# A change to a kernel

A Trainium2 kernel in Tile. Each change is traced through the code before it is run; then its result is given, and at the end why.

## The inputs

The reference program's inputs, by name, type and shape:

~~~text
L0_attn_hidden_states: float32 [8, 512, 256]
L0_attn_Wq: float32 [256, 256]
L0_attn_Wk: float32 [256, 256]
L0_attn_Wv: float32 [256, 256]
L0_attn_Wb: float32 [4, 256]
L0_attn_conv_q: float32 [256, 4]
L0_attn_conv_k: float32 [256, 4]
L0_attn_conv_v: float32 [256, 4]
L0_attn_fir_s: float32 [4, 64, 3]
L0_attn_fir_m: float32 [4, 64, 15]
L0_attn_fir_l: float32 [4, 64, 63]
L0_attn_gate_w: float32 [4, 5, 256]
L0_attn_gate_b: float32 [4, 5]
L0_attn_log_temp: float32 [4, 1]
L0_attn_eps_param: float32 [4, 1]
L0_attn_norm_w: float32 [64]
L0_attn_Wo: float32 [256, 256]
L0_ffn_weight: float32 [256, 256]
L0_ffn_aux_weight1: float32 [256, 256]
L0_ffn_aux_weight2: float32 [256, 256]
L0_ffn_bias: float32 [256]
L1_attn_Wq: float32 [256, 1024]
L1_attn_bq: float32 [1024]
L1_attn_Wkv: float32 [256, 256]
L1_attn_bkv: float32 [256]
L1_attn_Wo: float32 [1024, 256]
L1_ffn_Wr: float32 [48, 256]
L1_ffn_W1: float32 [48, 4, 256, 256]
L1_ffn_b1: float32 [48, 4, 256]
L1_ffn_W2: float32 [48, 4, 256, 64]
L1_ffn_b2: float32 [48, 4, 64]
L2_attn_Wq: float32 [256, 256]
L2_attn_Wk: float32 [256, 256]
L2_attn_Wv: float32 [256, 256]
L2_attn_Wo: float32 [256, 256]
L2_attn_q_scale: float32 [16]
L2_attn_k_scale: float32 [16]
L2_ffn_w_gate: int32 [768, 256]
L2_ffn_w_up: int32 [768, 256]
L2_ffn_w_down: int32 [256, 768]
L3_attn_W_in: float32 [1024, 256]
L3_attn_W_conv: float32 [512, 1, 4]
L3_attn_b_conv: float32 [512]
L3_attn_W_xproj: float32 [48, 512]
L3_attn_W_dt: float32 [512, 16]
L3_attn_b_dt: float32 [512]
L3_attn_A_log: float32 [512, 16]
L3_attn_D: float32 [512]
L3_attn_W_out: float32 [256, 512]
L3_ffn_w_router: float32 [256, 8]
L3_ffn_w1: float32 [8, 256, 512]
L3_ffn_w3: float32 [8, 256, 512]
L3_ffn_w2: float32 [8, 512, 256]
L3_ffn_ws1: float32 [256, 512]
L3_ffn_ws3: float32 [256, 512]
L3_ffn_ws2: float32 [512, 256]
~~~

## The kernel

This version passes the check below. Parts that the changes do not touch are left out, as marked.

~~~python
import math
from contextlib import ExitStack, contextmanager
from itertools import chain
import concourse.bass as bass
import concourse.tile as tile
from concourse import mybir
from concourse._compat import with_exitstack
F32 = mybir.dt.float32
I32 = mybir.dt.int32
U32 = mybir.dt.uint32
U8 = mybir.dt.uint8
AF = mybir.ActivationFunctionType
# ... lines 13 to 16 left out
P = 128
NB = 8
L = 512
NT = 4
# ... lines 21 to 33 left out
class Kern:
    def __init__(self, ctx, tc, i):
# ... lines 36 to 38 left out
        self.xpool = ctx.enter_context(tc.tile_pool(name="xres", bufs=1))
        self.wpool = ctx.enter_context(tc.tile_pool(name="wts", bufs=1))
        self.small = ctx.enter_context(tc.tile_pool(name="small", bufs=3))
        self.dram = ctx.enter_context(tc.tile_pool(name="dram", bufs=1, space=DRAM))
        self.C = self.const.tile([P, 384], F32, name="C")
        nc.sync.dma_start(out=self.C, in_=i["consts"][:, 0:384])
        self.ident = self.C[:, C_ID:C_ID + 128]
# ... lines 46 to 49 left out
        self.XA = self.xpool.tile([P, NB, NT, D], F32, name="X")
        self.X = [self.XA[:, b] for b in range(NB)]
# ... lines 52 to 72 left out
        for _ in range(3):
# ... lines 74 to 77 left out
    def stats(self, tiles, tag):
# ... lines 79 to 81 left out
        for n, t in enumerate(tiles):
# ... lines 83 to 109 left out
    def norm_T(self, b, pool, psum, ptag, xn=None, dst=None):
# ... lines 111 to 114 left out
        for k in range(2):
            ps = psum.tile([P, L], F32, tag=ptag, name=f"pxT{b}_{k}")
            for n in range(NT):
                nc.tensor.transpose(
                    ps[:, n * P:(n + 1) * P], xn[:, n, k * P:(k + 1) * P], self.ident)
# ... lines 120 to 132 left out
    def add_norm(self, b, ys, pool, tag="yn", halves=(), parts=1):
# ... lines 134 to 138 left out
        for n, ps in enumerate(halves):
# ... lines 140 to 149 left out
    def project_out(self, b, chunks, psum, ptag, pool, tag="yn", leave=False, parts=1):
        nc = self.nc
        ys, halves = [], []
        for half in range(2):
            ps = psum.tile([P, 2, D], F32, tag=ptag, name=f"py{b}_{half}")
            for j in range(2):
                n = 2 * half + j
                for c, (lhsT, rhs) in enumerate(chunks):
# ... lines 158 to 160 left out
                ys.append(ps[:, j, :])
            halves.append(ps)
# ... lines 163 to 175 left out
    K.nc.sync.dma_start(out=w[0:1, 1536:1792], in_=K.i["l0f_b"])
# ... lines 177 to 181 left out
    K.nc.sync.dma_start(out=w[:, 2560:3072], in_=K.i["l1_pe"])
    K.nc.sync.dma_start(out=w[:, 3072:3081], in_=K.i["l1_b"])
    K.nc.sync.dma_start(out=w[0:1, 3088:3216], in_=K.i["l1_bv"])
# ... lines 185 to 189 left out
    K.nc.sync.dma_start(out=w[:, 96:480], in_=K.i["l1f_b1"])
# ... lines 191 to 195 left out
    K.nc.sync.dma_start(out=w[:, 1536:1568], in_=K.i["l2_row"].partition_broadcast(P))
# ... lines 197 to 212 left out
    K.nc.sync.dma_start(out=w[0:16, 3456:3968], in_=K.i["l3_wdt"])
# ... lines 214 to 218 left out
    K.nc.sync.dma_start(out=w[:, 16:24], in_=K.i["consts"][:, C_IOTA:C_IOTA + 8])
def l0_attn(K):
    nc, tc = K.nc, K.tc
    w = K.W["l0_attn"]
    W = w[:, 0:2 * A_END].rearrange("p (k n) -> p k n", k=2)
    row = w[:, 2304:2332]
    H, J, G = 4, 8, 32
    HALF = NB // 2
    with ExitStack() as es:
# ... lines 228 to 233 left out
        fd = dram("fd", G, 3 * 192 * 8)
# ... lines 235 to 237 left out
        q_d, k_d, v_d = (dram(c, NB * P, 1024) for c in "qkv")
        g_d = dram("g", NB * 32, 64)
        pq_d = dram("pq", NB * H, L)
        t_d, tt_d = dram("t", NB * 32, 4096), dram("tt", NB * 32, 4096)
        f_d = dram("f", NB * J, D * 64)
        def window(t, offset, *ap):
            a = t[0:1, 0:1]
            return bass.AP(tensor=a.tensor, offset=a.offset + offset, ap=[list(x) for x in ap])
        wo = w[:, 2400:2912].rearrange("p (k n) -> p k n", k=2)
        for k in range(2):
            nc.vector.tensor_scalar(
                wo[:, k, :], W[:, k, A_O:A_O + D], W[:, k, A_NW:A_NW + 1], None, ALU.mult)
        lg = w[:, 2912:2976].rearrange("p (k n) -> p k n", k=2)
        nc.vector.memset(lg[:, :, 24:32], 0.0)
        nc.vector.tensor_copy(lg[:, :, 0:24], W[:, :, A_BG:A_BG + 24])
        sel = w[:, 2976:3104].rearrange("p (c n) -> p c n", c=4)
        nc.vector.memset(sel, 0.0)
        for r in range(2):
            half = slice(64 * r, 64 * r + 64)
            for c in range(4):
                nc.vector.memset(sel[half, c, 24 + 2 * c + r:25 + 2 * c + r], 1.0)
        itemp = cst.tile([P, H], F32, name="itemp")
        nc.scalar.activation(itemp, row[:, 20:24], AF.Exp, scale=-1.0)
        epsc = cst.tile([P, H], F32, name="epsc")
        nc.vector.tensor_scalar(epsc, row[:, 24:28], 0.0, 0.2, ALU.max, ALU.min)
        c1 = cst.tile([P, H], F32, name="c1")
        nc.vector.tensor_scalar(c1, epsc, -5.0, 1.0, ALU.mult, ALU.add)
        SSK = cst.tile([P, NB, NT, H], F32, name="SSK")
        def inverse(g):
            flat = K.XA[:, HALF * g:HALF * g + HALF].rearrange("p b n d -> p (b n d)")
            T = flat.rearrange("p (i j) -> p i j", i=64)
            nc.sync.dma_start(out=flat, in_=s_d[g * P:(g + 1) * P, :])
            gb = pin.tile([P, 64], F32, tag="gb", name=f"gb{g}")
            nc.sync.dma_start(
                out=gb, in_=window(g_d, g * P * 64, (64, P), (1, 64)))
            gn = pin.tile([P, 64], F32, tag="gn", name=f"gn{g}")
            nc.vector.tensor_scalar(gn, gb, -1.0, None, ALU.mult)
            yield
            def blocks(t, at, *ap):
                return bass.AP(tensor=t.tensor, offset=t.offset + at,
                               ap=[list(t.ap[0])] + [list(x) for x in ap])
            both = blocks(flat, 0, (2080, 2), (64, 32), (1, 32))
            nc.vector.tensor_tensor(
                both, both, blocks(gn, 0, (32, 2), (1, 32), (0, 32)), ALU.mult)
            yield
            for j in range(1, 31):
                r = 31 - j
                tmp = pin.tile([P, 512], F32, tag="tmp", name=f"tmp{g}_{j}")
                tmp = tmp[:, 0:2 * r * j].rearrange("p (q a b) -> p q a b", q=2, a=r)
                low = blocks(flat, 64 * (j + 1), (2080, 2), (64, r), (1, j))
                nc.vector.tensor_tensor(
                    tmp, blocks(flat, 64 * (j + 1) + j, (2080, 2), (64, r), (0, j)),
                    blocks(flat, 64 * j, (2080, 2), (0, r), (1, j)), ALU.mult)
                nc.vector.tensor_tensor(low, low, tmp, ALU.add)
                if j % 2:
                    yield
            nc.vector.tensor_tensor(
                both, both, blocks(gb, 0, (32, 2), (0, 32), (1, 32)), ALU.mult)
            yield True
            nc.gpsimd.affine_select(
# ... lines 298 to 303 stand in the diff
                nc.scalar.copy(tt, T[:, :, 16 * q:16 * q + 16].rearrange("p i j -> p j i"))
                nc.scalar.dma_start(
                    out=tt_d[g * P:(g + 1) * P, 1024 * q:1024 * q + 1024],
                    in_=tt.rearrange("p i j -> p (i j)"))
                yield
        @contextmanager
        def behind():
            with ExitStack() as stack:
                traced = nc.cur_bb.bb.instructions
                for e in (mybir.EngineType.SP, mybir.EngineType.DVE,
                          mybir.EngineType.Activation, mybir.EngineType.Pool):
                    stack.enter_context(tc.issue_after(
                        next(x for x in reversed(traced) if x.engine == e)))
                yield
        def strengths(g, p):
            rw = p.tile([32, 2, 4, 64], F32, tag="rws", name=f"rws{g}")
            for m, at in enumerate((0, 28)):
# ... lines 321 to 326 stand in the diff
            den = rw[:, 1].rearrange("p h t -> p (h t)")
# ... lines 328 to 333 stand in the diff
                    in_=bt[J * b:J * b + J, :])
        TTs = [K.XA[:, 2 * i:2 * i + 2].rearrange("p b n d -> p (b n d)").rearrange(
            "p (n h t) -> p n h t", n=NT, h=H) for i in range(2)]
        def load_tt(b):
            TT = TTs[b if b < 2 else 2 + b % 3]
            if b < 2:
                nc.gpsimd.memset(TT[64:128, :, :, 0:64], 0.0)
            nc.gpsimd.memset(TT[0:64, :, :, 64:128], 0.0)
            for r in range(2):
                half = slice(64 * r, 64 * r + 64)
                nc.sync.dma_start(
                    out=TT[half, :, :, half].rearrange("p n h t -> p (n h) t"),
                    in_=window(tt_d, (b * 32 + r * 16) * 4096,
                               (64, 64), (4096, NT * H), (1, 64)))
# ... lines 348 to 353 stand in the diff
                prw = pool(ef, "pr", 2, space=PSUM)
                zero = p1.tile([32, 1024], F32, tag="S", name="zero")
                nc.gpsimd.memset(zero, 0.0)
                pf = pmm.tile([81, D], F32, tag="mm", name="pfd")
                for c in range(2):
                    nc.tensor.transpose(pf[:, c * P:(c + 1) * P], W[:, c, A_FS:A_FL + 63], K.ident)
                taps_T = p1.tile([81, D], F32, tag="rw", name="taps_T")
                nc.scalar.copy(taps_T, pf)
                for f, (col, taps) in enumerate(((A_FS, 3), (A_FM, 15), (A_FL, 63))):
                    at = 1536 * f + 8 * (P - taps)
                    nc.sync.dma_start(
                        out=window(fd, 1536 * f, (4608, G), (1, 8 * (P - taps))),
                        in_=zero[:, 0:8 * (P - taps)])
                    nc.sync.dma_start(
                        out=window(fd, 1536 * f + 1024, (4608, G), (1, 512)), in_=zero[:, 0:512])
                    nc.sync.dma_start(
                        out=window(fd, at, (8, taps), (4608, G), (1, 8)),
                        in_=taps_T[col - A_FS:col - A_FS + taps].rearrange("u (g c) -> u g c", c=8))
                def front(b):
                    xT = K.norm_T(b, p1, pmm, "mm", dst=p2.tile([P, 2, L], F32, tag="xT", name=f"xT{b}"))
                    pr = prw.tile([32, L], F32, tag="rw", name=f"prw{b}")
                    for k in range(2):
                        nc.tensor.matmul(
                            pr, lhsT=lg[:, k, :], rhs=xT[:, k, :], start=(k == 0), stop=False)
                    qT = p3.tile([P, 2, L], F32, tag="qk", name=f"qT{b}")
                    kT = p3.tile([P, 2, L], F32, tag="qk", name=f"kT{b}")
                    vT = p1.tile([P, 2, 64 + L], F32, tag="vT", name=f"vT{b}")
                    nc.gpsimd.memset(vT[:, :, 0:64], 0.0)
                    for j, (col, dst) in enumerate(
                            ((A_K, kT), (A_Q, qT), (A_V, vT[:, :, 64:64 + L]))):
                        for c in range(2):
                            ps = pmm.tile([P, L], F32, tag="mm", name=f"pj{b}_{j}_{c}")
                            for k in range(2):
                                nc.tensor.matmul(
                                    ps, lhsT=W[:, k, col + c * P:col + (c + 1) * P],
                                    rhs=xT[:, k, :], start=(k == 0), stop=(k == 1))
                            cc = A_CV + 4 * (1, 0, 2)[j]
                            cw = W[:, c, cc:cc + 4]
                            acc = p2.tile([P, L], F32, tag="cacc", name=f"ca{b}_{j}_{c}")
                            nc.scalar.mul(acc, ps, cw[:, 3:4])
                            for s in range(1, 4):
                                nc.vector.scalar_tensor_tensor(
                                    acc[:, s:], ps[:, :L - s], cw[:, 3 - s:4 - s], acc[:, s:],
                                    ALU.mult, ALU.add)
                            nc.scalar.activation(dst[:, c, :], acc, AF.Silu)
                            yield
                            if j < 2:
                                sq = p2.tile([P, L], F32, tag="sq", name=f"sq{b}_{j}_{c}")
                                nc.scalar.activation(sq, dst[:, c, :], AF.Square)
                                nc.tensor.matmul(
                                    pr, lhsT=sel[:, 2 * (1 - j) + c, :], rhs=sq, start=False,
                                    stop=(j == 1 and c == 1))
                    rw = p1.tile([32, L], F32, tag="rw", name=f"rw{b}")
                    nc.scalar.copy(rw, pr)
                    nc.sync.dma_start(
                        out=window(rows_d, b * J * 2048, (64, 32), (2048, J), (1, 64)),
                        in_=rw.rearrange("r (j t) -> r j t", j=J))
                    nc.sync.dma_start(out=q_d[b * P:(b + 1) * P, :], in_=qT.rearrange("p c t -> p (c t)"))
                    nc.sync.dma_start(out=k_d[b * P:(b + 1) * P, :], in_=kT.rearrange("p c t -> p (c t)"))
                    pt = pmm.tile([P, NT, 32], F32, tag="mm", name=f"prt{b}")
                    for n in range(NT):
                        nc.tensor.transpose(
                            pt[:, n, :], rw[:, n * P:(n + 1) * P], K.ident[0:32, 0:32])
                    nc.vector.tensor_copy(SSK[:, b], pt[:, :, 28:32])
                    yield
                    for j in range(0, J, 2):
                        ps = pmm.tile([P, 2, D], F32, tag="mm", name=f"pvw{b}_{j}")
                        for m in range(2):
                            for c in range(2):
                                at = 64 * (j + m)
                                nc.tensor.transpose(
                                    ps[:, m, c * P:(c + 1) * P], vT[:, c, at:at + P], K.ident)
                        nc.scalar.copy(Vw[:, b, j:j + 2, :], ps)
                        yield
                    S = p1.tile([P, NT, H, P], F32, tag="S", name=f"S{b}")
                    for n in range(0, NT, 2):
                        pss = [pmm.tile([P, 2, 2, P], F32, tag="mm", name=f"pkk{b}_{n}_{r}")
                               for r in range(2)]
                        for m in range(2):
                            for c in range(2):
                                for r in range(2):
                                    kh = kT[64 * r:64 * r + 64, c, (n + m) * P:(n + m + 1) * P]
                                    nc.tensor.matmul(
                                        pss[r][:, m, c, :], lhsT=kh, rhs=kh, start=True, stop=True)
                        for r in range(2):
                            nc.scalar.copy(S[:, n:n + 2, r::2, :], pss[r])
                    for r in range(2):
                        half = slice(64 * r, 64 * r + 64)
                        nc.sync.dma_start(
                            out=window(s_d, (b * 32 + r * 16) * 4096,
                                       (64, 64), (4096, NT * H), (1, 64)),
                            in_=S[half, :, :, half].rearrange("p n h t -> p (n h) t"))
                    nc.sync.dma_start(
                        out=s10_d[b * 64:(b + 1) * 64, :].rearrange("p (n h t) -> p n h t", n=NT, h=H),
                        in_=S[64:128, :, :, 0:64])
# ... lines 449 to 492 stand in the diff
                        gz[:, h], gz[:, h],
                        row[:, 5 * h:5 * h + 5, None].to_broadcast([P, 5, 64]), ALU.add)
                    nc.vector.tensor_scalar(gz[:, h], gz[:, h], itemp[:, h:h + 1], None, ALU.mult)
                    nc.vector.tensor_reduce(
                        gm[:, h, :], gz[:, h].rearrange("p f t -> p t f"), AX.X, ALU.max)
                    nc.vector.tensor_tensor(
                        gz[:, h], gz[:, h], gm[:, h, None, :].to_broadcast([P, 5, 64]),
                        ALU.subtract)
                    nc.scalar.activation(gz[:, h], gz[:, h], AF.Exp)
                    nc.vector.tensor_reduce(
                        gm[:, h, :], gz[:, h].rearrange("p f t -> p t f"), AX.X, ALU.add)
                    nc.vector.reciprocal(gm[:, h, :], gm[:, h, :])
                    nc.vector.tensor_scalar(gm[:, h, :], gm[:, h, :], c1[:, h:h + 1], None, ALU.mult)
                    nc.vector.tensor_tensor(
                        gz[:, h], gz[:, h], gm[:, h, None, :].to_broadcast([P, 5, 64]), ALU.mult)
                    nc.vector.tensor_scalar(
                        gt[:, h, 0:3, :], gz[:, h, 0:3, :], epsc[:, h:h + 1], None, ALU.add)
                    nc.vector.tensor_scalar(
                        gt[:, h, 3, :], gz[:, h, 4, :], epsc[:, h:h + 1], None, ALU.add)
                def query_scales():
                    nc.vector.tensor_scalar(
                        ssq, rw_all[:, 20:24, :].rearrange("p h t -> p (h t)"), 1e-6, None, ALU.add)
                    rq = K.rsqrt(ssq, 256, "rq", p1)
                    rq = rq.rearrange("p (h t) -> p h t", h=H)
                    for h in range(H):
                        nc.vector.scalar_tensor_tensor(
                            rq[:, h, :], gz[:, h, 3, :], epsc[:, h:h + 1], rq[:, h, :],
                            ALU.add, ALU.mult)
                    for b in range(NB):
                        nc.sync.dma_start(
                            out=window(pq_d, b * H * L, (64, J), (L, H), (1, 64)),
                            in_=rq[J * b:J * b + J])
                def value_scales():
                    sk = SSK.rearrange("p b n h -> p (b n h)")
# ... lines 527 to 539 stand in the diff
                    for half in range(2):
                        ps = pmm.tile([P, 2, 4, 64], F32, tag="fir", name=f"pf{g}_{half}")
                        for m in range(2):
                            for r in range(2):
                                c = 4 * r + 2 * half + m
# ... lines 545 to 557 stand in the diff
                    nc.gpsimd.tensor_tensor(s2, s1[:, :, 0, :], s1[:, :, 1, :], ALU.add)
                    for r in range(2):
# ... lines 560 to 587 stand in the diff
        pmm = pool(es, "pm2", 3, space=PSUM)
        pst = pool(es, "pst", 2, space=PSUM)
        pseq = pool(es, "ps", 3, space=PSUM)
        for i in range(3):
            t = p1.tile([P, NT, H, P], F32, name=f"TT{i}")
            nc.gpsimd.memset(t[64:128, :, :, 0:64], 0.0)
            TTs.append(t)
        Us = []
        ones2 = p1.tile([P, P], F32, name="ones2")
        nc.gpsimd.memset(ones2, 0.0)
        for r in range(2):
            half = slice(64 * r, 64 * r + 64)
            nc.gpsimd.memset(ones2[half, half], -0.5 / 64)
        T1s = [p1.tile([P, NT, H, 32], F32, name=f"T1{i}") for i in range(2)]
        W21s = [p1.tile([P, NT, H, 32], F32, name=f"W21{i}") for i in range(2)]
        for i in range(2):
            t = p1.tile([P, 2, H, 64], F32, name=f"U{i}")
            nc.gpsimd.memset(t, 0.0)
            Us.append(t)
        states = []
        for i in range(4):
            t = p1.tile([P, 2, P], F32, name=f"state{i}")
            nc.gpsimd.memset(t, 0.0)
            states.append(t)
        def loads(b):
            TT = TTs[b if b < 2 else 2 + b % 3]
            TS = p2.tile([P, NT, H, 64], F32, tag="TS", name=f"TS{b}")
            if b > 1:
                load_tt(b)
            nc.sync.dma_start(
                out=T1s[b % 2][64:96].rearrange("p n h t -> p (n h) t"),
                in_=window(t_d, (b * 32 + 16) * 4096, (64, 32), (4096, NT * H), (1, 32)))
            nc.sync.dma_start(
                out=TS[0:64].rearrange("p n h t -> p (n h) t"),
                in_=window(t_d, b * 32 * 4096, (64, 64), (4096, NT * H), (1, 64)))
            nc.sync.dma_start(
                out=TS[64:128].rearrange("p n h t -> p (n h t)"), in_=s10_d[b * 64:(b + 1) * 64, :])
            qT = p2.tile([P, 2, L], F32, tag="qT", name=f"bq{b}", bufs=3)
            kT = p2.tile([P, 2, L], F32, tag="kT", name=f"bk{b}", bufs=3)
            PQ = p1.tile([P, 2, L], F32, tag="PQ", name=f"PQ{b}")
            V = p2.tile([P, NT, D], F32, tag="V", name=f"bv{b}")
            F = p2.tile([P, 2, L], F32, tag="F", name=f"bf{b}")
            nc.sync.dma_start(out=kT.rearrange("p c t -> p (c t)"), in_=k_d[b * P:(b + 1) * P, :])
            nc.sync.dma_start(out=qT.rearrange("p c t -> p (c t)"), in_=q_d[b * P:(b + 1) * P, :])
            for r in range(2):
                nc.sync.dma_start(
                    out=PQ[64 * r:64 * r + 64],
                    in_=window(pq_d, (b * H + r) * L, (0, 64), (2 * L, 2), (1, L)))
            nc.sync.dma_start(out=V.rearrange("p n d -> p (n d)"), in_=v_d[b * P:(b + 1) * P, :])
            for c in range(2):
                nc.sync.dma_start(
                    out=F[:, c, :].rearrange("p (j t) -> p j t", j=J),
                    in_=window(f_d, b * J * D * 64 + c * P * 64, (64, P), (D * 64, J), (1, 64)))
            nc.gpsimd.tensor_tensor(qT, qT, PQ, ALU.mult)
            return TT, TS, qT, kT, V, F
        def back(b, TT, TS, qT, kT, V, F):
            T1, W21 = T1s[b % 2], W21s[b % 2]
# ... lines 645 to 669 left out
            nc.scalar.mul(TS[two[0], :, :, 0:32], px[two[0]], -1.0)
            nc.vector.tensor_scalar(TT[one[0], :, :, two[0]], px[one[0]], -1.0, None, ALU.mult)
            nc.scalar.mul(TT[one[1], :, :, two[1]], px[one[1]], -1.0)
            yield
            for m in range(2):
# ... lines 675 to 690 left out
                nc.scalar.mul(TT[0:64, ns, :, 64:128], ps, -1.0)
                yield
            oT = p1.tile([P, 2, L], F32, tag="oT", name=f"oT{b}", bufs=2)
            sq = p1.tile([P, 2, L], F32, tag="sq", name=f"sq{b}", bufs=2)
            S = None
            for n in range(NT):
                u_ = f"{b}_{n}"
                tok = slice(n * P, (n + 1) * P)
                if n % 2 == 0:
                    att = p2.tile([P, 2, H, P], F32, tag="at", name="at" + u_)
# ... lines 701 to 710 left out
                    for r in range(2):
                        nc.vector.tensor_tensor(
                            att[:, :, r::2, :], pss[r],
                            K.up[:, None, None, :].to_broadcast([P, 2, 2, P]), ALU.mult)
                at = att[:, n % 2]
                if n < NT - 1:
                    pk = pmm.tile([P, D], F32, tag="mm", name="pk" + u_)
                    for c in range(2):
                        nc.tensor.transpose(pk[:, c * P:(c + 1) * P], kT[:, c, tok], K.ident)
                    kt = p2.tile([P, D], F32, tag="kt", name="kt" + u_)
                    nc.scalar.copy(kt, pk)
                R = V[:, n]
                if n > 0:
# ... lines 724 to 728 left out
                    R = p2.tile([P, D], F32, tag="R", name="R" + u_)
# ... lines 730 to 736 left out
                u = p2.tile([P, D], F32, tag="u", name="u" + u_)
# ... lines 738 to 768 left out
            ro = p1.tile([P, 2, L], F32, tag="ro", name=f"ro{b}")
# ... lines 770 to 785 left out
            K.project_out(b, [(oT[:, c, :], wo[:, c, :]) for c in range(2)], pmm, "mm", p1)
        K.log_exp_tables()
        K.log_exp = True
        ahead = {b: loads(b) for b in range(2)}
        live, begun, steps = [back(0, *ahead[0])], 1, 0
        while live:
            for x in list(live):
                if next(x, x) is x:
                    live.remove(x)
            steps += 1
            if begun == 2 and steps % 2:
                with behind():
                    next(inv, None)
            if begun < NB and steps >= 16:
                live.append(back(begun, *ahead[begun]))
                begun, steps = begun + 1, 0
                assert begun < HALF or next(inv, 0) == 0
                if begun < NB:
                    ahead[begun] = loads(begun)
        K.log_exp = False
def l0_ffn(K):
    nc, tc = K.nc, K.tc
    w = K.W["l0_ffn"]
    W = w[:, 0:1536].rearrange("p (k n) -> p k n", k=2)
# ... lines 810 to 826 left out
                ps = ps4.tile([P, 2, D], F32, tag="py", name=f"py{b}_{half}")
# ... lines 828 to 837 left out
def l1_attn(K):
    nc, tc = K.nc, K.tc
    w = K.W["l1_attn"]
    W = w[:, 0:2560].rearrange("p (k n) -> p k n", k=2)
    pe, bq, bv = w[:, 2560:3072], w[:, 3072:3081], w[0:1, 3088:3216]
    H = 8
    ch = K.choice = Choice(K)
    ch.counters()
    with ExitStack() as es:
# ... lines 847 to 861 left out
        def front(b):
            xT = K.norm_T(b, s1, pmm, "mm")
            yield
            QT[b] = sb.tile([P, H, L], F32, tag="QT", name=f"QT{b}")
            kT[b] = sb.tile([P, L], F32, tag="kT", name=f"kT{b}")
            for h in (H, *range(H)):
                ps = pmm.tile([P, L], F32, tag="mm", name=f"pq{b}_{h}")
                for k in range(2):
                    nc.tensor.matmul(
                        ps, lhsT=W[:, k, h * P:(h + 1) * P], rhs=xT[:, k, :],
                        start=(k == 0), stop=(k == 1))
                dst = QT[b][:, h, :] if h < H else kT[b]
                nc.vector.scalar_tensor_tensor(dst, ps, bq[:, h:h + 1], pe, ALU.add, ALU.add)
                if h == H:
                    nc.gpsimd.tensor_scalar(dst, dst, 1.0 / math.sqrt(128), None, ALU.mult)
                yield
            V[b] = sb.tile([P, NT, P], F32, tag="V", name=f"V{b}")
            ps = pmm.tile([P, NT, P], F32, tag="mm", name=f"pv{b}")
            for n in range(NT):
                nc.tensor.matmul(ps[:, n, :], lhsT=K.ones, rhs=bv, start=True, stop=False)
                for k in range(2):
                    nc.tensor.matmul(
                        ps[:, n, :], lhsT=xT[:, k, n * P:(n + 1) * P],
                        rhs=W[:, k, 1152:1280], start=False, stop=(k == 1))
            nc.scalar.copy(V[b], ps)
# ... lines 887 to 901 left out
        def turn(b, h, qt, p, PT):
            pt = pT.tile([P, NT, P], F32, tag="t", name=f"t{b}_{h}_{qt}")
            for kt in range(qt + 1):
                nc.tensor.transpose(pt[:, kt, :], p[:, kt * P:(kt + 1) * P], K.ident)
# ... lines 906 to 932 left out
        for _ in front(0):
            pass
        for b in range(NB):
            for h in range(H):
# ... lines 937 to 940 left out
                if h == 3 and b + 1 < NB:
                    nxt = front(b + 1)
                for qt in range(NT):
                    late.append((b, h, qt, scores(b, h, qt)))
                    if len(late) > 2:
                        behind(*late.pop(0))
                    if qt % 2:
                        next(nxt, None)
                    for _ in range((RATE[b] + 3 - qt) // 4):
                        next(sort, None)
            for _ in nxt:
                pass
        for t in late:
            behind(*t)
        for _ in sort:
            pass
class Choice:
    E, NL, K = 48, 10, 128
    GROUPS = ((0, 1), (2, 3), (4, 5), (6,), (7,))
    def __init__(self, K):
# ... lines 961 to 972 left out
        nc.scalar.dma_start(
            out=self.out_d.rearrange("(n p) d -> p n d", p=P),
            in_=zero[:, None, :].to_broadcast([P, NB * NT, D]))
# ... lines 976 to 980 left out
        for g, seqs in enumerate(self.GROUPS):
# ... lines 982 to 984 left out
        G = len(self.GROUPS)
        self.VV = cst.tile([P, G, k], F32, name="VV")
        self.TAB = cst.tile([P, G, k, 2], F32, name="TAB")
# ... lines 988 to 990 left out
        K, nc = self.kern, self.kern.nc
# ... lines 992 to 1009 left out
    def lists(self, g):
# ... lines 1011 to 1037 left out
        for j, x in enumerate((self.VV[0:E, g, :], odd)):
            last = g == len(self.GROUPS) - 1 and j == 1
            yield from self.merge(x, f"{g}_{j}", last)
    def merge(self, x, uid, last):
# ... lines 1042 to 1048 left out
        while s and not last:
            u = self.sb.tile([E, k], F32, tag="mg", name=f"mg{uid}_{s}")
            a, b = (v.rearrange("p (m h s) -> p m h s", h=2, s=s) for v in (t, u))
            for h, op in enumerate((ALU.min, ALU.max)):
# ... lines 1053 to 1059 left out
    def slots(self, cst, sb, psum, ptag):
        K, nc = self.kern, self.kern.nc
        E, NL, k, G = self.E, self.NL, self.K, len(self.GROUPS)
# ... lines 1063 to 1067 left out
        cnt = cst.tile([P, 2, G], F32, name="cnt")
        for j, op in enumerate((ALU.is_gt, ALU.is_ge)):
            t = cst.tile([P, G, k], F32, name=f"cmp{j}")
# ... lines 1071 to 1074 left out
        both = cst.tile([E, 2, G, 2], F32, name="both")
        nc.vector.tensor_copy(both[:, :, :, 0], cnt[0:E])
        nc.vector.tensor_copy(both[:, :, :, 1], cnt[up])
        gt, ge = (both[:, j].rearrange("p g h -> p (g h)") for j in range(2))
        eq = cst.tile([E, NL], F32, name="eq")
        nc.vector.tensor_tensor(eq, ge, gt, ALU.subtract)
# ... lines 1081 to 1085 left out
        nc.vector.tensor_tensor_scan(end[:, 1:], one, gt, 0.0, ALU.mult, ALU.add)
# ... lines 1087 to 1091 left out
        fe = cst.tile([P, G, 2], F32, name="fe")
# ... lines 1093 to 1095 left out
        at = cst.tile([P, G], F32, name="at")
        nc.vector.tensor_tensor(at, self.start, fe[:, :, 0], ALU.subtract)
        ati = cst.tile([P, G], U32, name="ati")
# ... lines 1099 to 1102 left out
        for g in range(G):
# ... lines 1104 to 1107 left out
            win.append(t)
# ... lines 1109 to 1114 left out
        own = [cst.tile([P, G, k], F32, name=f"own{j}") for j in range(2)]
        for j, op in enumerate((ALU.is_ge, ALU.is_lt)):
            nc.vector.tensor_tensor(
                own[j], self.slot[:, None, :].to_broadcast([P, G, k]),
                fe[:, :, j:j + 1].to_broadcast([P, G, k]), op)
        nc.vector.tensor_tensor(own[0], own[0], own[1], ALU.mult)
        pgot = [psum.tile([P, E], F32, tag=ptag, name=f"pgot{j}") for j in range(2)]
        for j in (1, 0):
            for g, t in enumerate(win):
# ... lines 1124 to 1130 left out
                nc.tensor.matmul(
                    pgot[j], lhsT=v, rhs=self.sel, start=(g == 0), stop=(g == G - 1))
# ... lines 1133 to 1137 left out
    def counters(self):
        K, nc, cst, E, k = self.kern, self.kern.nc, self.cst, self.E, self.K
        G = len(self.GROUPS)
        self.slot = cst.tile([P, k], F32, name="slot")
        self.start = cst.tile([P, G], F32, name="start")
        for t, n, step, m in ((self.slot, k, 1, 0), (self.start, G, k, G * k)):
# ... lines 1144 to 1147 left out
        nc.gpsimd.tensor_tensor(self.sel, K.ident[:, 0:E], K.ident[:, 64:64 + E], ALU.add)
def l1_ffn(K):
# ... lines 1150 to 1153 left out
    with ExitStack() as es:
# ... lines 1155 to 1164 left out
        for _ in ch.lists(len(ch.GROUPS) - 1):
            pass
        wT, iT = ch.slots(cst, sb, pmm, "mm")
        for e in range(E):
# ... lines 1169 to 1179 left out
            for c in range(2):
                nc.tensor.transpose(ps[:, c, :], xg[:, c * P:(c + 1) * P], K.ident)
# ... lines 1182 to 1214 left out
    K.late = late
def l2_attn(K):
    nc, tc = K.nc, K.tc
    w = K.W["l2_attn"]
    W = w[:, 0:1536].rearrange("p (k n) -> p k n", k=2)
    row = w[:, 1536:1568]
    wo = w[:, 2048:2560].rearrange("p (k n) -> p k n", k=2)
    with ExitStack() as es:
# ... lines 1223 to 1241 left out
        def padding(j):
            for t in (qkp, va, mx):
# ... lines 1244 to 1247 left out
                nc.scalar.activation(
                    t[j].rearrange(f"p {names} -> p ({names})"),
                    K.ident[:, 0:1].to_broadcast([P, n]), AF.Identity, scale=0.0)
# ... lines 1251 to 1273 left out
        def moments(tiles, tag):
# ... lines 1275 to 1277 left out
            for n, t in enumerate(tiles):
# ... lines 1279 to 1296 left out
        def front(b, res):
# ... lines 1298 to 1337 left out
            nc.vector.tensor_tensor(
                f, f, half_row[:, None, :].to_broadcast([P, NT, 32]), ALU.mult)
            yield
            for n in range(NT):
                nc.gpsimd.tensor_tensor(
                    QKP[:, n, :, 0:16], QKP[:, n, :, 0:16],
                    f[:, n, :, None].to_broadcast([P, 32, 16]), ALU.mult)
# ... lines 1345 to 1348 left out
            for n in range(NT):
                pv = pmm.tile([P, D], F32, tag="mm", name=f"pv{b}_{n}")
                for k in range(2):
                    nc.tensor.matmul(
                        pv, lhsT=xT[:, k, n * P:(n + 1) * P], rhs=W[:, k, 512:768],
                        start=(k == 0), stop=(k == 1))
                res["v"] = twice_silu(VA[:, n, :, 0:16], pv, 16, f"v{b}_{n}")
                yield
        def turned(src, g, uid):
            ps = pmm.tile([P, L], F32, tag="mm", name="pt" + uid)
            for n in range(NT):
                nc.tensor.transpose(
                    ps[:, n * P:(n + 1) * P],
                    src[:, n, 4 * g:4 * g + 4].rearrange("p h d -> p (h d)"), K.ident)
# ... lines 1363 to 1368 left out
        def keys(i):
# ... lines 1370 to 1374 left out
            for m in range(2):
                nc.gpsimd.tensor_tensor(
                    KZs[i][:, m, :], KT, own[:, m:m + 1].to_broadcast([P, L]), ALU.mult)
        def maxima(i, qt, js):
# ... lines 1379 to 1382 left out
            for j in js:
# ... lines 1384 to 1388 left out
                tiles.append(ps)
# ... lines 1390 to 1399 left out
        def weights(i, kt, js):
# ... lines 1401 to 1407 left out
            for j in js:
# ... lines 1409 to 1413 left out
                tiles.append(ps)
# ... lines 1415 to 1436 left out
        def spread(b, g, OS, O):
            ps = pmm.tile([P, NT * 4, 32], F32, tag="mm", name=f"pot{b}_{g}")
            for n in range(NT):
                nc.tensor.transpose(
                    ps[:, 4 * n:4 * n + 4, :].rearrange("p h d -> p (h d)"),
                    OS[:, n * P:(n + 1) * P], K.ident)
# ... lines 1443 to 1445 left out
            for n in range(NT):
                nc.vector.tensor_tensor(
                    o4[:, n, 4 * g:4 * g + 4, :], ps[:, 4 * n:4 * n + 4, 0:16],
                    rs[:, 4 * n:4 * n + 4, :].to_broadcast([P, 4, 16]), ALU.mult)
        def finish(b, O):
            OT = s1.tile([P, 2, L], F32, tag="OT", name=f"OT{b}")
            for k in range(2):
                ps = pmm.tile([P, L], F32, tag="mm", name=f"pOT{b}_{k}")
                for n in range(NT):
                    nc.tensor.transpose(
                        ps[:, n * P:(n + 1) * P], O[:, n, k * P:(k + 1) * P], K.ident)
# ... lines 1457 to 1471 left out
        fronts = [front(b, res[b]) for b in range(NB)]
# ... lines 1473 to 1491 left out
        def among(s, half):
            b, at = s // 16, (s % 16, half)
            with ExitStack() as stack:
                held(stack)
                if b + 1 < NB:
                    for _ in range(NEXT.get(at, 0)):
                        next(fronts[b + 1], None)
                if b and at in LAST:
                    next(ends[b - 1], None)
        padding(0)
        for _ in fronts[0]:
            pass
# ... lines 1504 to 1537 left out
        for _ in ends[NB - 1]:
            pass
def l3_attn(K):
# ... lines 1541 to 1543 left out
    W = w[:, 2048:2048 + 4 * M_END].rearrange("p (k n) -> p k n", k=4)
    wdt = w[0:16, 3456:3968]
    NS, STEPS = 16, 32
    with ExitStack() as es:
# ... lines 1548 to 1572 left out
        for c in range(4):
            for s in range(5):
                col = M_D if s == 4 else M_CV + 3 - s
                nc.vector.tensor_scalar(
                    dg[:, c, s, :], K.ident, W[:, c, col:col + 1], None, ALU.mult)
# ... lines 1578 to 1584 left out
        def moments(tiles, tag):
# ... lines 1586 to 1589 left out
            for n, x in enumerate(tiles):
# ... lines 1591 to 1615 left out
        def turn_x(b, key="xT"):
# ... lines 1617 to 1619 left out
            for k in range(2):
                ps = pmm.tile([P, L], F32, tag="mm", name=f"p{key}{b}_{k}")
                for n in range(NT):
                    nc.tensor.transpose(
                        ps[:, n * P:(n + 1) * P], xn[:, n, k * P:(k + 1) * P], K.ident)
                out.append((R[b][key][:, k, :], ps))
# ... lines 1626 to 1733 left out
        def gate(b, h):
            for m, y in enumerate(R[b].pop(("y", h))):
# ... lines 1736 to 1738 left out
        def turn_g(b, h):
# ... lines 1740 to 1742 left out
            for c in range(2):
                ps = pmm.tile([P, L], F32, tag="mm", name=f"pg{b}_{h}_{c}")
                for n in range(NT):
                    nc.tensor.transpose(
                        ps[:, n * P:(n + 1) * P], t[:, n, c * P:(c + 1) * P], K.ident)
                out.append((R[b]["g", h][:, c, :], ps))
# ... lines 1749 to 1776 left out
        def spread(k):
            if k < len(order):
# ... lines 1779 to 1786 left out
                on.tensor_tensor(
                    dBs[k], R[b]["du", h], B[:, None, :].to_broadcast([P, 2, L]), ALU.mult)
# ... lines 1789 to 1803 left out
        def weigh(k):
            nc.gpsimd.tensor_tensor(
                hs[k], hs[k], row_C.pop(k)[:, None, :].to_broadcast([P, 2, L]), ALU.mult)
# ... lines 1807 to 1810 left out
        def summed(k):
            b, h, n = order[k]
            t = hs.pop(k)
            for q in range(NT):
                for c in range(2):
                    nc.tensor.matmul(
                        R[b]["y", h][q // 2][:, q % 2, c * P:(c + 1) * P],
                        lhsT=t[:, c, q * P:(q + 1) * P], rhs=K.ident, is_transpose=True,
# ... lines 1819 to 1821 left out
        def in_order(last):
            traced, prev = nc.cur_bb.bb.instructions, {}
            start = next(k for k in reversed(range(len(traced))) if traced[k] is last) + 1
# ... lines 1825 to 1838 left out
        def pieces(b, p):
# ... lines 1840 to 1860 left out
            if b == 0:
                for p0, p1 in ((1, 6), (2, 7), (3, 8), (4, 9), (5, 10)):
                    ffn[p1] = ffn.pop(p0)
# ... lines 1864 to 1870 left out
            if p == 22 and b < NB:
                todo.append((burst, b))
# ... lines 1873 to 1917 left out
        for k in range(len(order) + 17):
# ... lines 1919 to 1928 left out
            elif p == 24 and len(now) > 1:
                now.append(now.pop(0))
# ... lines 1931 to 1946 left out
def l3_ffn(K):
# ... lines 1948 to 1958 left out
    with ExitStack() as es:
# ... lines 1960 to 1969 left out
        def load_weights(src, uid, sel, dst=None):
            ts = []
            for n, (nm, s, k) in enumerate(zip(("w1", "w3", "w2"), src, (2, 2, 4))):
# ... lines 1973 to 1977 left out
                ts.append(t)
            return ts
        def experts(xT, n, ws, pool, uid):
# ... lines 1981 to 1983 left out
            for c in range(0, 4, m):
                pg = []
                for ww in (w1, w3):
# ... lines 1987 to 1992 left out
                    pg.append(ps)
# ... lines 1994 to 1997 left out
        def down(hT, ts, w2, uid):
            ps = pY.tile([P, len(ts), D], F32, tag="y", name=f"y{uid}")
            for j, n in enumerate(ts):
# ... lines 2001 to 2011 left out
        def route(b, sb):
# ... lines 2013 to 2025 left out
            nc.vector.tensor_tensor(g, pl, m[:, :, None].to_broadcast([P, NT, E]), ALU.subtract)
# ... lines 2027 to 2029 left out
            nc.vector.tensor_tensor(g, g, m[:, :, None].to_broadcast([P, NT, E]), ALU.mult)
# ... lines 2031 to 2037 left out
            for j in range(2):
                nc.vector.tensor_scalar(
                    WT[:, j, b * NT:(b + 1) * NT], v8[:, :, j], 2.0 / 3.0, None, ALU.mult)
                nc.vector.tensor_tensor(
                    O[j][:, :, b * NT:(b + 1) * NT].rearrange("p e n -> p n e"),
                    iota[:, None, :].to_broadcast([P, NT, E]),
                    f8[:, :, j:j + 1].to_broadcast([P, NT, E]), ALU.is_equal)
        def places(cst):
            def tile(name, *shape, dtype=F32):
                return cst.tile([P, *shape], dtype, name=name)
# ... lines 2048 to 2059 left out
            for j, t in enumerate((K.up, ones)):
# ... lines 2061 to 2092 left out
            def wide(v):
                return v[:, :, None].to_broadcast([P, E, TT])
# ... lines 2095 to 2115 left out
            for j, (at, n) in enumerate(((0, NBIG), (NBIG, NSMALL))):
                nc.vector.tensor_tensor(
                    ge[:, at:at + n], jf[:, 0:n, None].to_broadcast([P, n, E - 1]),
                    end[:, j, None, 0:E - 1].to_broadcast([P, n, E - 1]), ALU.is_ge)
# ... lines 2120 to 2122 left out
        def table(cst, sb, hi, lo):
# ... lines 2124 to 2135 left out
            for j in range(2):
                for c in range(0, TT, S):
                    A = sb.tile([P, S, P], F32, tag="oa", name=f"oa{j}_{c}")
                    nc.vector.tensor_tensor(
                        A, at[:, None, :].to_broadcast([P, S, P]),
                        lo[:, j, c:c + S, None].to_broadcast([P, S, P]), ALU.is_equal)
                    B = sb.tile([P, S, NH], F32, tag="ob", name=f"ob{j}_{c}")
                    nc.vector.tensor_tensor(
                        B, at[:, None, 0:NH].to_broadcast([P, S, NH]),
                        hi[:, j, c:c + S, None].to_broadcast([P, S, NH]), ALU.is_equal)
                    V = sb.tile([P, S, 2, NH], F32, tag="ov", name=f"ov{j}_{c}")
                    nc.vector.tensor_tensor(
                        V, B[:, :, None, :].to_broadcast([P, S, 2, NH]),
                        val[:, j, c:c + S, :, None].to_broadcast([P, S, 2, NH]), ALU.mult)
# ... lines 2150 to 2177 left out
        def block(j, his, sb):
# ... lines 2179 to 2185 left out
            for n, h in enumerate(his):
# ... lines 2187 to 2190 left out
                for k in range(2):
                    nc.tensor.transpose(
                        ps[:, k, n * P:(n + 1) * P], xb[:, k * P:(k + 1) * P], K.ident)
# ... lines 2194 to 2197 left out
            for n, h in enumerate(his):
# ... lines 2199 to 2206 left out
                given.append(sc)
        spare = K.wslot("spare_attn")[:, 0:3072].rearrange("p (w n) -> p w n", w=3)
        ws = load_weights([i["l3f_s1"], i["l3f_s3"], i["l3f_s2"]], "sh", lambda s: s, spare)
        with ExitStack() as front:
            sb = pool("f", 2, front)
            fc = pool("g", 1, front)
# ... lines 2213 to 2239 left out
def kernel_body(ctx: ExitStack, tc: tile.TileContext, i: dict, out: bass.AP,
                         layers=LAYERS):
    K = Kern(ctx, tc, i)
    layers[0][1](K)
    K.load_x(i["x"])
    for n, (_, _, run) in enumerate(layers):
# ... lines 2246 to 2320 left out
~~~

## The check

Each version is built for the chip and then run in the instruction-level simulator with its race detector on. The run must end, and the outputs must be finite and agree with the reference within bounds. A version can fail by a data race, a semaphore race, a deadlock, NaN or inf, wrong values, a read of memory that it has not written, or a refusal by the build. The simulator fills memory that was never written with NaN and refuses most reads of bytes that still belong to an earlier tile. Tile gives a tile its slot at its first write; tiles of one tag take their slots in the order in which the code first writes them, while other ready work may be reordered; a deadlock over slots is found when the kernel is built. The race detector takes semaphore waits and drains, with what follows from them, as order. Queue order serves between TensorE's matmuls and transposes, except in the row-tile case below; on another engine it does not order a compute instruction's write after an earlier compute instruction's read, whatever the distance. It also counts as data races, when nothing orders them, two engines on one PSUM bank and 32-partition quadrant, reads included; two matmuls from different row tiles of one tiling mode into one bank and quadrant; and two Pool instructions in which different Q7 cores both read or both write the same 16 partitions, the cores being counted from each operand's start partition. A wait on an engine's compute instruction covers its earlier compute instructions. Most reads of SBUF or PSUM bytes last written under another tensor's name are refused, padding included.

## Change 1, to the kernel above

~~~diff
--- before.py
+++ after.py
@@ -298,6 +298,7 @@
                 out=T, in_=T, compare_op=ALU.is_gt, fill=0.0, base=0,
                 pattern=[[1, 64], [-1, 64]], channel_multiplier=0)
             nc.gpsimd.tensor_copy(flat[:, 0:4096:65], gb)
+            yield
             nc.sync.dma_start(out=t_d[g * P:(g + 1) * P, :], in_=flat)
             for q in range(4):
                 tt = pin.tile([P, 16, 64], F32, tag="tt", name=f"tt{g}_{q}", bufs=2)
@@ -321,6 +322,7 @@
                 nc.sync.dma_start(
                     out=rw[:, m].rearrange("p h t -> p (h t)"),
                     in_=rows_d[32 * g:32 * g + 32, at * 64:at * 64 + 256])
+            yield
             bt = p.tile([32, 256], F32, tag="bts", name=f"bts{g}")
             nc.scalar.activation(bt, rw[:, 0].rearrange("p h t -> p (h t)"), AF.Tanh, scale=0.5)
             nc.vector.tensor_scalar(bt, bt, 0.5, 0.5, ALU.mult, ALU.add)
@@ -328,6 +330,7 @@
             nc.vector.tensor_scalar(den, den, 1e-6, None, ALU.add)
             nc.vector.reciprocal(den, den)
             nc.vector.tensor_tensor(bt, bt, den, ALU.mult)
+            yield
             for b in range(HALF):
                 nc.sync.dma_start(
                     out=window(g_d, (HALF * g + b) * 2048, (256, NT), (1024, 2), (1, 256)),
@@ -348,6 +351,24 @@
         with ExitStack() as e1:
             pv = pool(e1, "v", 1)
             Vw = pv.tile([P, NB, J, D], F32, name="Vw")
+            rw_all = pv.tile([P, 24, 64], F32, name="rw_all")
+            gt = pv.tile([P, H, 4, 64], F32, name="gt")
+            gm = pv.tile([P, 256], F32, name="wgm").rearrange("p (h t) -> p h t", h=H)
+            bands = [K.XA[:, HALF + 2 * i:HALF + 2 * i + 2].rearrange(
+                "p b n d -> p (b n d)").rearrange("p (f t c) -> p f t c", f=4, c=8)
+                for i in range(2)]
+            def clear(t):
+                nc.gpsimd.memset(t[:, 0:3], 0.0)
+                nc.vector.tensor_copy(
+                    t[:, 3], K.ident[:, 64:128, None][:, ::-1, :].to_broadcast([P, 64, 8]))
+            def load_band(g):
+                t = bands[g if g < 2 else 2 + g % 3]
+                nc.sync.dma_start(
+                    out=t[:, 2].rearrange("p t c -> p (t c)"),
+                    in_=window(fd, (3 * g + 2) * 1536, (8, P), (1, 512)))
+                nc.sync.dma_start(
+                    out=t[48:128, 0:2].rearrange("p f t c -> p f (t c)"),
+                    in_=window(fd, 3 * g * 1536 + 384, (8, 80), (1536, 2), (1, 512)))
             with ExitStack() as ef:
                 p1, p2, p3 = pool(ef, "a", 1), pool(ef, "b", 2), pool(ef, "d", 3)
                 pmm = pool(ef, "pm", 6, space=PSUM)
@@ -449,44 +470,32 @@
                 inv = iter(())
                 inverted = True
                 for b in range(NB):
-                    for _ in front(b):
+                    for n, _ in enumerate(front(b)):
                         inverted = inverted or next(inv)
+                        if b == NB - 1 and n == 2:
+                            for g in range(2):
+                                clear(bands[g])
+                                load_band(g)
                     if b == HALF - 1:
-                        strengths(0, p1)
+                        for _ in strengths(0, p1):
+                            pass
                         inv = inverse(0)
                         inverted = next(inv)
                 assert inverted
             with ExitStack() as ef:
                 p1, p2 = pool(ef, "fa", 1), pool(ef, "fb", 2)
                 pmm = pool(ef, "pf", 6, space=PSUM)
-                NB_T = 3
                 s1s = p1.tile([P, 4, 2, 64], F32, name="s1")
-                gt = p1.tile([P, H, 4, 64], F32, name="gt")
-                gm = p1.tile([P, 256], F32, name="wgm").rearrange("p (h t) -> p h t", h=H)
                 ssq = p1.tile([P, 256], F32, name="wssq")
-                rw_all = p1.tile([P, 24, 64], F32, name="rw_all")
                 for r in range(2):
                     nc.sync.dma_start(
                         out=rw_all[64 * r:64 * r + 64].rearrange("p r t -> p (r t)"),
                         in_=rows_d[:, 256:28 * 64])
-                toep = []
-                for i in range(NB_T):
-                    t = p1.tile([P, 4, 64, 8], F32, name=f"toep{i}")
-                    nc.gpsimd.memset(t, 0.0)
-                    nc.vector.tensor_copy(
-                        t[:, 3],
-                        K.ident[:, 64:128, None][:, ::-1, :].to_broadcast([P, 64, 8]))
-                    toep.append(t)
-                def load_toep(g):
-                    t = toep[g % NB_T]
-                    nc.sync.dma_start(
-                        out=t[:, 2].rearrange("p t c -> p (t c)"),
-                        in_=window(fd, (3 * g + 2) * 1536, (8, P), (1, 512)))
-                    nc.sync.dma_start(
-                        out=t[48:128, 0:2].rearrange("p f t c -> p f (t c)"),
-                        in_=window(fd, 3 * g * 1536 + 384, (8, 80), (1536, 2), (1, 512)))
-                for g in range(NB_T):
-                    load_toep(g)
+                for i in range(3):
+                    bands.append(p1.tile([P, 4, 64, 8], F32, name=f"band{i}"))
+                    clear(bands[2 + i])
+                for g in range(2, 5):
+                    load_band(g)
                 gz = rw_all[:, 0:20, :].rearrange("p (h f) t -> p h f t", h=H)
                 def gates(h):
                     nc.vector.tensor_tensor(
@@ -527,13 +536,17 @@
                     nc.vector.tensor_scalar(sk, sk, 1e-6, None, ALU.add)
                     rk = K.rsqrt(sk, NB * NT * H, "rk", p1)
                     nc.vector.tensor_tensor(sk, sk, rk, ALU.mult)
-                def scaled_v(b):
-                    vs = p2.tile([P, NT, H, 64], F32, tag="vs", name=f"vs{b}")
-                    nc.vector.tensor_tensor(
-                        vs, Vw[:, b, 1::2, :].rearrange("p n (h d) -> p n h d", h=H),
-                        SSK[:, b, :, :, None].to_broadcast([P, NT, H, 64]), ALU.mult)
-                    nc.scalar.dma_start(
-                        out=v_d[b * P:(b + 1) * P, :], in_=vs.rearrange("p n h d -> p (n h d)"))
+                def scaled_v(b, n):
+                    if n == 0:
+                        vss[b] = p2.tile([P, NT, H, 64], F32, tag="vs", name=f"vs{b}")
+                    vs = vss[b]
+                    for h in range(H):
+                        nc.scalar.mul(
+                            vs[:, n, h, :], Vw[:, b, 2 * n + 1, 64 * h:64 * h + 64],
+                            SSK[:, b, n, h:h + 1])
+                    if n == NT - 1:
+                        nc.scalar.dma_start(
+                            out=v_d[b * P:(b + 1) * P, :], in_=vs.rearrange("p n h d -> p (n h d)"))
                 def filters(g):
                     h = g // 8
                     pr = p2.tile([P, 4, 4, 64], F32, tag="pr", name=f"pr{g}")
@@ -545,13 +558,13 @@
                                 nc.tensor.matmul(
                                     ps[64 * r:64 * r + 64, m],
                                     lhsT=Vw[:, :, :, 8 * g + c].rearrange("p b j -> p (b j)"),
-                                    rhs=toep[g % NB_T][:, :, :, c],
+                                    rhs=bands[g if g < 2 else 2 + g % 3][:, :, :, c],
                                     start=True, stop=True)
                         nc.vector.tensor_tensor(
                             pr[:, 2 * half:2 * half + 2], ps[:, :, :, ::-1],
                             gt[:, h, None].to_broadcast([P, 2, 4, 64]), ALU.mult)
-                    if g + NB_T < G:
-                        load_toep(g + NB_T)
+                    if 2 <= g < G - 3:
+                        load_band(g + 3)
                     s1 = s1s
                     nc.gpsimd.tensor_tensor(s1, pr[:, :, 0:2, :], pr[:, :, 2:4, :], ALU.add)
                     s2 = p2.tile([P, 4, 64], F32, tag="s2", name=f"s2_{g}")
@@ -560,28 +573,29 @@
                         nc.scalar.dma_start(
                             out=f_d[:, (8 * g + 4 * r) * 64:(8 * g + 4 * r + 4) * 64],
                             in_=s2[64 * r:64 * r + 64].rearrange("p c t -> p (c t)"))
+                vss = {}
                 gates(0)
+                value_scales()
                 for g in range(G):
                     filters(g)
                     with behind():
                         if g % 8 == 4 and g < 24:
                             gates(g // 8 + 1)
-                        if g == 2:
-                            value_scales()
                         if g == 22:
                             query_scales()
-                        if g % 4 == 3:
-                            scaled_v(g // 4)
-                        if g == 1:
-                            for _ in inv:
-                                pass
+                        scaled_v(g // NT, g % NT)
+                        if 1 <= g < 7:
+                            next(inv, None)
+                        if g == 7:
+                            assert next(inv, 0) == 0
                             for b in range(2):
                                 load_tt(b)
-                        if g == 4:
-                            strengths(1, p1)
-                        if g == 6:
+                            inv, inverted = strengths(1, p1), True
+                        if g in (8, 9):
+                            next(inv, None)
+                        if g == 9:
                             inv, inverted = inverse(1), False
-                        if g >= 6:
+                        if g > 9:
                             inverted = inverted or next(inv)
                 assert inverted
         p1, p2 = pool(es, "ba", 1), pool(es, "bb", 2)
~~~

### Trace

1. The diff in order, without judgement.
 - `inverse`: a `yield` between the diagonal copy and the DMA to `t_d`.
 - `strengths`: becomes a generator with two yields, one after the `rws` loads and one after the `bts` product. The DMAs to `g_d` follow the second.
 - Front scope: `rw_all`, `gt`, `gm` move into pool `v`. `bands` views XA blocks 4-5 and 6-7. `clear` and `load_band` are new.
 - Front loop: bands 0 and 1 are cleared and loaded at b=7, n=2. `strengths(0, p1)` is drained by a for loop.
 - Filter scope: the `toep` tiles go, and three `band` tiles are appended to `bands`.
 - `scaled_v(b, n)`: a quarter per call, on ScalarE, through `vss`.
 - `filters`: rhs and reload use the new band index.
 - Driver loop: `value_scales` moves ahead of it, the rest of `inverse(0)` spreads over g=1..6, `load_tt` goes to g=7, `strengths(1)` to g=7..9, and `inverse(1)` starts at g=9.

2. The new `yield` in `inverse`. Until `yield True` there is one yield after the loads, one after `both`, 15 for odd j in 1..29, then True: 18 in all. `inverse(0)` stands at True when the front loop ends, as `assert inverted` demands. The remaining resumptions are: select and copy; `t_d` plus q=0; q=1; q=2; q=3; then StopIteration. That makes five yields and a stop. `if 1 <= g < 7: next(inv, None)` gives exactly six calls, g=1 to 6, and at g=7 `next(inv, 0) == 0` holds. So `load_tt(0)` and `load_tt(1)`, which overwrite XA 0 to 3, are traced after the last read by `inverse(0)`, and all of `tt_d` for that group is written.

3. Does the longer tail of `inverse(1)` still end in time? In the back loop, `begun == 2 and steps % 2` holds at steps 1, 3, ..., 15, which is eight calls. Six are needed, so the assertion at begun=4 would see 0. The count closes.

4. `bands` in XA. Block size is NT*D = 1024 floats, two blocks are 2048, and f*t*c = 4*64*8 = 2048, so the shape fits. Are X[4..7] still needed when `clear` writes them? `front(7)` calls `norm_T(7)` as its first statement, and n=2 comes after three projections, so every front's trace of reading X precedes the clears. `inverse(0)` holds blocks 0 to 3 only. `inverse(1)` loads `flat` over blocks 4 to 7 when first advanced, at g=10, while bands 0 and 1 are last read by `filters(0)` and `filters(1)`. The views belong to one Tile tensor, so Tile makes the load wait for those matmuls. No new hazard appears here.

5. Contents of a band. `clear` writes f=0..2 to zero and f=3 to the reversed identity. `load_band` then writes f=2 on all partitions and f=0,1 on 48 to 127. Partitions 0 to 47 of f=0,1 keep the memset zero. The `fd` windows were written at the start of the front scope. Engine operands start at partition 0; only a DMA starts at 48. Every byte of rhs is written before use.

6. Band indices. g=0 and 1 use bands 0 and 1; g=2,3,4 use `2 + g % 3` = 4, 2, 3. The loads `range(2, 5)` hit the same three. At g=2, `load_band(5)` fills 2 + 5 % 3 = 4, just read by `filters(2)`. The last reload is g=28 with band 31 → 3, and 28 < 29 holds, so `filters(31)` has its band. This closes.

7. `scaled_v`. `scaled_v(g // NT, g % NT)` covers b=0..7, n=0..3 over 32 trips. `2 * n + 1` matches the old `1::2`, and the SSK scalar is [P, 1]. `value_scales` is traced before any call. Four heads fill each n, and the DMA goes out at n=3. The tag `vs` has two slots and only one tile is being filled at a time. It closes.

8. Space. Pool `v` grows by 6144 + 4096 + 1024 = 11264 bytes per partition during the fronts. Widths of the weight and constant pools are left out, so no total can be formed. In the filter scope those tiles only change pool, and two of the five bands cost nothing.

9. `strengths(1, p1)`, by hand. At g=7 the generator is created and no line of it runs. At g=8, `next(inv, None)` runs the two `rws` loads and stops at the first yield. At g=9, `next` runs tanh, scaling, rsqrt of `den`, reciprocal and the product, and stops at the second yield. Does anything advance it again? The very next lines are `if g == 9: inv, inverted = inverse(1), False`, which drops the generator.

10. Correction to step 9: the lines printed for `den` show an add and a reciprocal; any square root lies outside the printed lines. The yield count is unaffected. The loop `for b in range(HALF)` with `out=window(g_d, (HALF * g + b) * 2048, ...)` needs a third resumption, and with g=1 it never gets one. The call for group 0 is drained by `for _ in strengths(0, p1): pass`, so its DMAs exist.

11. Who else writes that part of `g_d`? Group 0 writes elements 0 to 8191, namely b=0..3 times 2048. Group 1 would write 8192 to 16383. No other printed line writes `g_d`. At g=10 the first `next(inv)` of `inverse(1)` loads `gb` from `window(g_d, g * P * 64, (64, P), (1, 64))`, offset 8192, 128*64 elements. That is precisely the unwritten half, and Tile has no writer there to wait for. `gn`, the scaling of `both` and the diagonal would all take from it.

12. Weighing. The counts for `inverse`, the bands and `scaled_v` close. The missing third resumption is certain on every schedule: the second half of `g_d` is read without ever being written. The simulator holds NaN in such memory, so NaN further on would be only the consequence. The forecast is a failure as a read of unwritten memory, at the `gb` load of `inverse(1)` or at its first use.

Verdict before the run: it reads memory that it has not written, or goes out of bounds (chance of passing: 3 in 100).

### Result

The version produced NaN or inf.

~~~text
NonfiniteError: l0g_105 has 8192 nan elements, 100%
~~~

## Trying a fix

Steps 9 to 11 found this fault. The 8192 NaN elements fit the 128 by 64 window of `g_d` that `gb` loads for `inverse(1)`; `l0g_105` is likely that tensor. The repair must resume `strengths(1, p1)` a third time before `inv` is replaced, so g=10 joins its turns.

~~~diff
--- before.py
+++ after.py
@@ -592,9 +592,9 @@
                                 load_tt(b)
                             inv, inverted = strengths(1, p1), True
-                        if g in (8, 9):
+                        if g in (8, 9, 10):
                             next(inv, None)
-                        if g == 9:
+                        if g == 10:
                             inv, inverted = inverse(1), False
-                        if g > 9:
+                        if g > 10:
                             inverted = inverted or next(inv)
                 assert inverted
~~~

The resumption at g=10 writes group 1's half of `g_d`, and `inverse(1)` first reads it at g=11, so Tile has a writer to wait for. The count is the main risk: 18 resumptions end at g=28, before the loop ends at g=31, and the six left over still fit the eight calls in the back loop. No tile is added. A race over the bands in XA that the NaN hid remains possible, but looks unlikely. Chance of passing: 88 in 100.

The patched version passed the check.

The pass confirms that the third resumption supplies the missing writes, and that `inverse(1)` still ends in time when it starts one trip later; the patched version was not run on a chip. The patch cures the fault and keeps the spreading of `strengths`. It gives up one trip of slack before `assert inverted`. Draining `inv` at g=9, just before the handover, would be another place to mend.

## Why change 1 failed

The rule comes from the code: what stands after a generator's last yield runs only if it is resumed once more, so this body, with two yields and the DMAs to `g_d` after the second, needs three resumptions before its variable is reassigned. The kernel before the change was safe because its plain call at g=4 ran whole. A chip would be harmed too: no instruction writes those bytes, so old DRAM contents would scale group 1's matrices (not run).

The trace in hindsight. The cause was right, but the kind of failure was not. Steps 9 and 11 decided it: two resumptions against two yields, then the read at offset 8192.

Step 12 forecasts the wrong kind: "The forecast is a failure as a read of unwritten memory", with NaN "only the consequence". The report is a `NonfiniteError`.

Step 9 is false in "rsqrt of `den`"; the code has an add of 1e-6 and `reciprocal`. Step 10 rightly names the add and the reciprocal, but its "any square root lies outside the printed lines" leaves open what the code settles: the whole body of `strengths` is printed and has none.

The patched version's pass supports steps 2 to 7, with `inverse(1)` starting one trip later than step 4 puts it. Step 8 could form no total because widths are left out; both versions were built, so space sufficed.

To carry over. When a change turns a function into a generator driven by numbered trips, see which writes stand after the last yield, and count its yields, plus one if any work stands there, against the resumptions made before the variable is reassigned and before those writes are read.
